# Shorter secant step in the top-k threshold search, and expert one-hots built directly from integer indices

A Trainium2 kernel in raw Bass, reviewed for correctness before it was run.

## The reference

~~~python
import numpy as np
import jax
import jax.numpy as jnp
def _softmax(x, axis=-1):
    return jax.nn.softmax(x, axis=axis)
def _gelu(x):
    return jax.nn.gelu(x, approximate=True)
def _silu(x):
    return jax.nn.silu(x)
def _sigmoid(x):
    return jax.nn.sigmoid(x)
def _layernorm(x, axis=-1, eps=1e-05):
    m = jnp.mean(x, axis=axis, keepdims=True)
    v = jnp.var(x, axis=axis, keepdims=True)
    return (x - m) / jnp.sqrt(v + eps)
def _scatter_add(tgt, idx, src, axis=0):
    return tgt.at[idx].add(src)
def _segment_sum(src, seg, n):
    return jax.ops.segment_sum(src, seg, n)
kernel_name = 'mk_xattn_ffn_d1_seqx_r4_555d32'
def setup_inputs(seed: int=0):
    np.random.seed(seed)
    _w = jnp.asarray
    def _rec_inputs():
        import jax
        import jax.numpy as jnp
        _rk = jax.random.key(seed)
        x = 0.5 + 0.2887 * jax.random.normal(jax.random.fold_in(_rk, 1), (4, 512, 512), jnp.float32)
        _lenS = 512 - jax.random.randint(jax.random.fold_in(_rk, 7), (4,), 0, max(1, 512 // 4) + 1, jnp.int32)
        _lenS2 = 512 - jax.random.randint(jax.random.fold_in(_rk, 8), (4,), 0, max(1, 512 // 4) + 1, jnp.int32)
        _ctx_512P = jax.random.normal(jax.random.fold_in(_rk, 11), (4, 16, 128), jnp.float32)
        _ctx_512c = jax.random.dirichlet(jax.random.fold_in(_rk, 511), 0.3 * jnp.ones((16,), jnp.float32), (4, 512))
        _ctx_512t = jnp.einsum('bsk,bkd->bsd', _ctx_512c, _ctx_512P)
        _ctx_512t = _ctx_512t * jax.lax.rsqrt(jnp.mean(jnp.square(_ctx_512t)) + 1e-12) * 0.953939
        ctx_512 = -0.000392918 + 0.999932 * (_ctx_512t + 0.3 * jax.random.normal(jax.random.fold_in(_rk, 611), (4, 512, 128), jnp.float32))
        return (x, ctx_512)
    x, ctx_512 = _rec_inputs()
    def _L0_xattn_setup():
        import jax, jax.numpy as jnp
        import numpy as np
        B, N, D = (16, 512, 128)
        H = 4
        TOP_K_RATIO = 0.3
        key = jax.random.key(seed)
        k1, k2, k3, k4 = jax.random.split(key, 4)
        h = jax.random.normal(k1, (B, N, D), dtype=jnp.float32)
        adj_raw = jax.random.uniform(k2, (B, N, N), dtype=jnp.float32)
        lim = 1.0 / np.sqrt(D)
        Wq = jax.random.uniform(k3, (D, D), minval=-lim, maxval=lim, dtype=jnp.float32)
        Wk = jax.random.uniform(k4, (D, D), minval=-lim, maxval=lim, dtype=jnp.float32)
        gamma_raw = jnp.float32(-0.85)
        return {'h': h, 'adj_raw': adj_raw, 'Wq': Wq, 'Wk': Wk, 'gamma_raw': gamma_raw}
    _L0_xattn_all = _L0_xattn_setup()
    _L0_xattn_in = {k: v for k, v in _L0_xattn_all.items() if k in ('Wq', 'Wk', 'gamma_raw')}
    del _L0_xattn_all
    def _L0_ffn_setup():
        import jax, jax.numpy as jnp
        import numpy as np
        BS, SLEN, DIM = (2, 512, 512)
        HIDDEN = 352
        E = 8
        TOP_K = 2
        ROUTE_SCALE = 1.0
        def _grouped_swiglu(xr, w1, w2, w3, group_sizes):
            xb = xr.astype(jnp.bfloat16)
            w1t = jnp.swapaxes(w1, 1, 2).astype(jnp.bfloat16)
            w3t = jnp.swapaxes(w3, 1, 2).astype(jnp.bfloat16)
            w2t = jnp.swapaxes(w2, 1, 2).astype(jnp.bfloat16)
            h = jax.nn.silu(jax.lax.ragged_dot(xb, w1t, group_sizes))
            h = h * jax.lax.ragged_dot(xb, w3t, group_sizes)
            return jax.lax.ragged_dot(h, w2t, group_sizes).astype(xr.dtype)
        key = jax.random.key(seed)
        ks = jax.random.split(key, 9)
        s = 0.02
        return {'x': jax.random.normal(ks[0], (BS, SLEN, DIM), jnp.float32), 'gate_w': jax.random.normal(ks[1], (E, DIM), jnp.float32) * s, 'w1': jax.random.normal(ks[2], (E, HIDDEN, DIM), jnp.float32) * s, 'w2': jax.random.normal(ks[3], (E, DIM, HIDDEN), jnp.float32) * s, 'w3': jax.random.normal(ks[4], (E, HIDDEN, DIM), jnp.float32) * s, 'sw1': jax.random.normal(ks[5], (HIDDEN, DIM), jnp.float32) * s, 'sw2': jax.random.normal(ks[6], (DIM, HIDDEN), jnp.float32) * s, 'sw3': jax.random.normal(ks[7], (HIDDEN, DIM), jnp.float32) * s, 'expert_bias': jnp.zeros((E,), jnp.float32)}
    _L0_ffn_all = _L0_ffn_setup()
    _L0_ffn_in = {k: v for k, v in _L0_ffn_all.items() if k in ('gate_w', 'w1', 'w2', 'w3', 'sw1', 'sw2', 'sw3', 'expert_bias')}
    del _L0_ffn_all
    return {'x': x, 'ctx_512': ctx_512, 'L0_xattn_Wq': _L0_xattn_in['Wq'], 'L0_xattn_Wk': _L0_xattn_in['Wk'], 'L0_xattn_gamma_raw': _L0_xattn_in['gamma_raw'], 'L0_ffn_gate_w': _L0_ffn_in['gate_w'], 'L0_ffn_w1': _L0_ffn_in['w1'], 'L0_ffn_w2': _L0_ffn_in['w2'], 'L0_ffn_w3': _L0_ffn_in['w3'], 'L0_ffn_sw1': _L0_ffn_in['sw1'], 'L0_ffn_sw2': _L0_ffn_in['sw2'], 'L0_ffn_sw3': _L0_ffn_in['sw3'], 'L0_ffn_expert_bias': _L0_ffn_in['expert_bias']}
def reference(x, ctx_512, L0_xattn_Wq, L0_xattn_Wk, L0_xattn_gamma_raw, L0_ffn_gate_w, L0_ffn_w1, L0_ffn_w2, L0_ffn_w3, L0_ffn_sw1, L0_ffn_sw2, L0_ffn_sw3, L0_ffn_expert_bias):
    import jax
    import jax.numpy as jnp
    def _L0_xattn_ref(h, adj_raw, Wq, Wk, gamma_raw):
        import jax, jax.numpy as jnp
        import numpy as np
        B, N, D = (16, 512, 128)
        H = 4
        TOP_K_RATIO = 0.3
        b, n, dm = h.shape
        d = dm // H
        Q = (h @ Wq.T).reshape(b, n, H, d).transpose(0, 2, 1, 3)
        K = (h @ Wk.T).reshape(b, n, H, d).transpose(0, 2, 1, 3)
        sim = jnp.einsum('bhnd,bhmd->bnm', Q, K) / (jnp.sqrt(jnp.float32(d)) * H)
        k = max(1, int(n * TOP_K_RATIO))
        topk_vals = jax.lax.top_k(sim, k)[0]
        threshold = topk_vals[:, :, -1:]
        sparse_mask = (sim >= threshold).astype(sim.dtype)
        A_learned = jax.nn.sigmoid(sim) * sparse_mask
        A_learned = (A_learned + jnp.swapaxes(A_learned, -1, -2)) * 0.5
        gamma = jax.nn.sigmoid(gamma_raw)
        return (1.0 - gamma) * adj_raw + gamma * A_learned
    def _L0_ffn_ref(x, gate_w, w1, w2, w3, sw1, sw2, sw3, expert_bias):
        import jax, jax.numpy as jnp
        import numpy as np
        BS, SLEN, DIM = (2, 512, 512)
        HIDDEN = 352
        E = 8
        TOP_K = 2
        ROUTE_SCALE = 1.0
        def _grouped_swiglu(xr, w1, w2, w3, group_sizes):
            xb = xr.astype(jnp.bfloat16)
            w1t = jnp.swapaxes(w1, 1, 2).astype(jnp.bfloat16)
            w3t = jnp.swapaxes(w3, 1, 2).astype(jnp.bfloat16)
            w2t = jnp.swapaxes(w2, 1, 2).astype(jnp.bfloat16)
            h = jax.nn.silu(jax.lax.ragged_dot(xb, w1t, group_sizes))
            h = h * jax.lax.ragged_dot(xb, w3t, group_sizes)
            return jax.lax.ragged_dot(h, w2t, group_sizes).astype(xr.dtype)
        bs, slen, dim = x.shape
        xt = x.reshape(bs * slen, dim)
        scores = jax.nn.sigmoid((xt @ gate_w.T).astype(jnp.float32))
        _, sel = jax.lax.top_k(scores + expert_bias[None, :], TOP_K)
        top_scores = jnp.take_along_axis(scores, sel, axis=1) * ROUTE_SCALE
        sel_flat = sel.reshape(-1)
        num_tokens_per_expert = jnp.zeros((E,), jnp.int32).at[sel_flat].add(1)
        order = jnp.argsort(sel_flat, stable=True)
        scores_sorted = top_scores.reshape(-1)[order].astype(x.dtype)
        tok_idx = order // TOP_K
        routed_in = xt[tok_idx] * scores_sorted[:, None]
        routed_out = _grouped_swiglu(routed_in, w1, w2, w3, num_tokens_per_expert)
        shared = jax.nn.silu(xt @ sw1.T) * (xt @ sw3.T) @ sw2.T
        out = shared.at[tok_idx].add(routed_out)
        return out.reshape(bs, slen, dim)
    x = x + _L0_xattn_ref(ctx_512, _layernorm(x, axis=-1), L0_xattn_Wq, L0_xattn_Wk, L0_xattn_gamma_raw)
    x = x + _L0_ffn_ref(_layernorm(x, axis=-1), L0_ffn_gate_w, L0_ffn_w1, L0_ffn_w2, L0_ffn_w3, L0_ffn_sw1, L0_ffn_sw2, L0_ffn_sw3, L0_ffn_expert_bias)
    return x
_drawn_inputs = setup_inputs
def setup_inputs(seed=0):
    import zlib
    import numpy as np
    out = dict(_drawn_inputs(seed))
    spreads = {'L0_ffn_expert_bias': (0.0, 0.535)}
    factors = {'L0_ffn_gate_w': 3.914, 'L0_ffn_w1': 3.094, 'L0_ffn_w2': 3.071, 'L0_ffn_w3': 3.077}
    for name, (base, spread) in spreads.items():
        noise = np.random.default_rng([zlib.crc32(name.encode()), seed]).standard_normal(out[name].shape)
        drawn = base * np.exp(spread * noise) if base else spread * noise
        out[name] = jnp.asarray(drawn.astype(out[name].dtype))
    for name, factor in factors.items():
        out[name] = (out[name] * factor).astype(out[name].dtype)
    return out
~~~

## The kernel before

This version passed the check below.

Parts that the change does not touch are left out, as marked.

~~~python
from contextlib import ExitStack
import concourse.bass as bass
from concourse import mybir
ALU = mybir.AluOpType
ACT = mybir.ActivationFunctionType
AX = mybir.AxisListType
F32 = mybir.dt.float32
BF16 = mybir.dt.bfloat16
U32 = mybir.dt.uint32
I32 = mybir.dt.int32
P = 128
NB = 4
N = 512
D = 512
DC = 128
TOK = NB * N
TB = N // P
NT = NB * TB
DK = D // P
E = 8
HID = 352
HC = [(c, min(P, HID - c)) for c in range(0, HID, P)]
NH = len(HC)
TOPK_ATT = int(N * 0.3)
ROUNDS = (TOPK_ATT - 1) // 8
SIM_SCALE = 1.0 / (32.0 ** 0.5 * 4.0)
EPS = 1e-5
NEG = -3.0e38
GUESS = (0.35, 0.52, 0.70)
AIM = float(TOPK_ATT - 4)
LEAST, MOST = float(TOPK_ATT - 8), float(TOPK_ATT - 1)
SLOTS = 2
REGION = TOK + P
U = 4
V = 8
ROWS_DVE = 3
OUT_BANK = (6, 4, 5, 0)
LAST_BANK = (6, 4, 5, 1)
ID = 2
NR = -(-(TOK * SLOTS // P + E - 1) // V) * V
IDLE = NR - TOK * SLOTS // P
ROWS = E * REGION + IDLE * P
NPAD = E + IDLE
def xattn_moe_kernel(nc, x, ctxT, wqT, wkT, gamma, gate_wT, w1T, w3T, w2T, sw1T, sw3T, sw2T, bias, out):
    xs_dram = nc.dram_tensor("xs_sorted", (ROWS, D + ID), BF16, kind="Internal").ap()
    ro_dram = nc.dram_tensor("routed_out", (TOK * SLOTS + NPAD * P, D), BF16, kind="Internal").ap()
    with ExitStack() as ctx:
        def sb(name, shape, dt=F32):
            return ctx.enter_context(nc.sbuf_tensor(name, shape, dt))
        def sem(name):
            return ctx.enter_context(nc.semaphore(name))
        bank = [ctx.enter_context(nc.psum_tensor(f"bank{i}", [P, 512], F32)) for i in range(8)]
        wq = sb("wq", [P, P])
        wk = sb("wk", [P, P])
        gw = sb("gw", [P, DK, E])
        shared_w = sb("shared_w", [P, 2 * DK * HID + NH * D])
        sw1 = shared_w[:, 0:DK * HID].rearrange("p (c h) -> p c h", c=DK)
        sw3 = shared_w[:, DK * HID:2 * DK * HID].rearrange("p (c h) -> p c h", c=DK)
        sw2 = shared_w[:, 2 * DK * HID:].rearrange("p (c d) -> p c d", c=NH)
        ew1 = sb("ew1", [P, E, DK * HID], BF16)
        ew3 = sb("ew3", [P, E, DK * HID], BF16)
        ew2 = sb("ew2", [P, E, NH * D], BF16)
        xr = sb("xr", [P, NT, D])
        hT = sb("hT", [P, 2, N])
        qT = sb("qT", [P, N])
        kT = sb("kT", [P, N])
        S = sb("S", [P, 2, TB, N])
        A = sb("A", [P, TB, N])
        y = sb("y", [P, TB, D])
        yT = sb("yT", [P, 2, DK, N])
        work = sb("work", [P, TB, N])
        junk = work[:, :, 0:N // 2].bitcast(BF16)
        junka = sb("junka", [P, N], BF16)
        sil = sb("sil", [P, 2, N])
        hsh = sb("hsh", [P, NH, N])
        xs = sb("xs", [P, 2, SLOTS, D + ID], BF16)
        zrow = sb("zrow", [P, D + ID * NPAD], BF16)
        ids = sb("ids", [P, NT, SLOTS], U32)
        rid = sb("rid", [P, V], U32)
        ident = sb("ident", [P, P])
        identb = sb("identb", [P, P], BF16)
        before = sb("before", [P, P], BF16)
        onesb = sb("onesb", [P, P], BF16)
        iota8 = sb("iota8", [P, E])
        iotap = sb("iotap", [P, 1])
        ebase = sb("ebase", [P, E])
        tri8 = sb("tri8", [P, E, E])
        k128 = sb("k128", [P, TOK // P])
        tnum = sb("tnum", [1, NR])
        mhalf = sb("mhalf", [P, TB])
        gam = sb("gam", [P, 4])
        bn = sb("bn", [P, TB, 6])
        mv = sb("mv", [P, NT, 2])
        ve = sb("ve", [P, NT])
        rs = sb("rs", [P, NT])
        cfa = sb("cfa", [P, NT])
        cfb = sb("cfb", [P, NT])
        bn2 = sb("bn2", [P, TB, 6])
        mv2 = sb("mv2", [P, TB, 2])
        ve2 = sb("ve2", [P, TB])
        rs2 = sb("rs2", [P, TB])
        nm2 = sb("nm2", [P, TB])
        m8 = sb("m8", [P, TB, 8])
        bns = sb("bns", [P, TB, 6])
        mvs = sb("mvs", [P, TB, 2])
        sds = sb("sds", [P, TB])
        half = sb("half", [P, TB])
        pt2 = sb("pt2", [P, 2, 3, 2, TB])
        ntg = sb("ntg", [P, 2, 3, TB])
        sgn = sb("sgn", [P, 2, 3, TB])
        over = sb("over", [P, 2, TB], U32)
        under = sb("under", [P, 2, TB], U32)
        den = sb("den", [P, TB])
        num = sb("num", [P, TB])
        dlt = sb("dlt", [P, TB])
        found = sb("found", [P, 1])
        need = sb("need", [P, TB])
        pick = sb("pick", [P, TB, 8])
        thr = sb("thr", [P, TB])
        flag = sb("flag", [1, 1], I32)
        onef = sb("onef", [P, 1])
        s8 = sb("s8", [P, 8])
        biasb = sb("biasb", [P, E])
        scT = sb("scT", [E, N])
        sc = sb("sc", [P, TB, E])
        scb = sb("scb", [P, TB, E])
        top = sb("top", [P, TB, 8])
        topi = sb("topi", [P, TB, 8], U32)
        topf = sb("topf", [P, TB, SLOTS])
        oh = sb("oh", [P, SLOTS, TB, E])
        tmp8 = sb("tmp8", [P, SLOTS, TB, E])
        gate = sb("gate", [P, SLOTS, TB])
        Mb = sb("Mb", [P, TB, E], BF16)
        pos = sb("pos", [P, TB, E])
        posf = sb("posf", [P, SLOTS, TB])
        posu = sb("posu", [P, NT, SLOTS], U32)
        carry = sb("carry", [P, E])
        padf = sb("padf", [P, E])
        padu = sb("padu", [P, E], U32)
        cnt = sb("cnt", [P, E])
        gt = sb("gt", [P, E, TOK // P])
        ntl = sb("ntl", [P, E])
        cumm = sb("cumm", [P, E, E])
        cum = sb("cum", [P, E])
        cmp = hT[0:1, 0, 0:NR * E].rearrange("p (t e) -> p t e", e=E)
        cmn = hT[0:1, 1, 0:NR * E].rearrange("p (t e) -> p t e", e=E)
        et = sb("et", [1, NR])
        cprev = sb("cprev", [1, NR])
        ete = sb("ete", [1, NR])
        rowf = sb("rowf", [1, NR])
        place8 = sb("place8", [1, V])
        word = sb("word", [1, NR // V])
        used_tiles = sb("used_tiles", [1, 1], I32)
        words = sb("words", [1, NR // V], I32)
        rowtab = sb("rowtab", [1, NR], I32)
        def bf(v, shape_from, **kw):
            return v.bitcast(BF16).rearrange(shape_from, **kw)
        xin = S[:, 0, :, :].bitcast(BF16)[:, :, 0:D + ID]
        osb = bf(S[:, 1, 0:2, :].rearrange("p a n -> p (a n)"), "p (u d) -> p u d", u=U)
        back = [bf(v, "p (t k d) -> p t k d", t=NT // 2, k=SLOTS)
                for v in (yT[:, :, :, :].rearrange("p a c n -> p (a c n)"), shared_w[:, 0:NT // 2 * SLOTS * D // 2])]
        xT = bf(S[:, 1, 2, :], "p (u c t) -> p u c t", u=2, c=DK)
        rsil = A[:, 0:2, 0:HID]
        rh = bf(A[:, 2, 0:NH * P], "p (u h) -> p u h", u=2)
        rhT = bf(A[:, 3, 0:NH * P // 2], "p (c t) -> p c t", c=NH)
        qkw_in = sem("qkw_in")
        ctx_in = [sem(f"ctx_in{b}") for b in range(NB)]
        x_in = [sem(f"x_in{b}") for b in range(NB)]
        small_in = sem("small_in")
        shared_in = sem("shared_in")
        experts_in = sem("experts_in")
        const_base = sem("const_base")
        consts = sem("consts")
        const_dve = sem("const_dve")
        gamma_tanh = sem("gamma_tanh")
        gamma_set = sem("gamma_set")
        tanh_done = sem("tanh_done")
        qk_mm = sem("qk_mm")
        qk_sb = sem("qk_sb")
        sim_mm = sem("sim_mm")
        sim_sb = sem("sim_sb")
        sig_done = sem("sig_done")
        masked = sem("masked")
        var_s = sem("var_s")
        std_s = sem("std_s")
        guesses = sem("guesses")
        signs = sem("signs")
        found_done = sem("found_done")
        window_mask = sem("window_mask")
        window_sum = sem("window_sum")
        flag_mm = sem("flag_mm")
        var1 = sem("var1")
        rstd1 = sem("rstd1")
        coef1 = sem("coef1")
        xln = sem("xln")
        v_dve = sem("v_dve")
        v_pool = sem("v_pool")
        at_mm = sem("at_mm")
        x2_done = sem("x2_done")
        var2 = sem("var2")
        rstd2 = sem("rstd2")
        coef2 = sem("coef2")
        y_done = sem("y_done")
        yt_mm = sem("yt_mm")
        yt_sb = sem("yt_sb")
        logit_mm = sem("logit_mm")
        score_done = sem("score_done")
        score_mm = sem("score_mm")
        gates = sem("gates")
        sel_done = sem("sel_done")
        rank_mm = sem("rank_mm")
        pos_done = sem("pos_done")
        xs_done = sem("xs_done")
        scat = [sem(f"scat{i}") for i in range(2 * SLOTS)]
        zero_set = sem("zero_set")
        id_set = sem("id_set")
        idle_zeroed = sem("idle_zeroed")
        pad_idx = sem("pad_idx")
        pad_out = sem("pad_out")
        tables = sem("tables")
        g_mm = sem("g_mm")
        u_mm = sem("u_mm")
        sil_done = sem("sil_done")
        hsh_done = sem("hsh_done")
        so_mm = sem("so_mm")
        so_add = sem("so_add")
        xin_in = [sem(f"xin_in{i}") for i in range(U)]
        rx_mm = sem("rx_mm")
        rx_sb = sem("rx_sb")
        rg_mm = sem("rg_mm")
        ru_mm = sem("ru_mm")
        rs_done = sem("rs_done")
        rh_done = sem("rh_done")
        rt_mm = sem("rt_mm")
        rt_sb = sem("rt_sb")
        ro_mm = sem("ro_mm")
# ... lines 237 to 247 left out
        def _(sp):
# ... lines 249 to 251 left out
            sp.dma_start(xr[:, 0:TB, :], x_v[:, 0:TB, :]).then_inc(x_in[0], 16)
            sp.dma_start(gam[:, 0:1], gamma.to_broadcast([P, 1])).then_inc(small_in, 16)
            sp.dma_start(biasb[:, :], bias.to_broadcast([P, E])).then_inc(small_in, 16)
            sp.dma_start(gw[:, :, :], gate_wT).then_inc(small_in, 16)
            sp.dma_start(hT[:, 1, :], ctxT[:, N:2 * N]).then_inc(ctx_in[1], 16)
# ... lines 257 to 299 left out
        def _(pool):
# ... lines 301 to 359 left out
            for b in range(NB):
# ... lines 361 to 367 left out
                for i in range(TB):
# ... lines 369 to 372 left out
                    for k in range(SLOTS):
# ... lines 374 to 376 left out
                        g_.indirect_dma_start(
                            xs_dram, bass.IndirectOffsetOnAxis(posu[:, g, k:k + 1], 0),
                            xs[:, g % 2, k, :], None).then_inc(scat[g % 2 * SLOTS + k], 16)
            pool.wait_ge(zero_set, 3)
            pool.wait_ge(pad_idx, 1)
            for e in range(E):
                g_.indirect_dma_start(xs_dram, bass.IndirectOffsetOnAxis(padu[:, e:e + 1], 0),
                                      zrow[:, ID * e:ID * e + D + ID], None).then_inc(pad_out, 16)
            for t in range(NR):
                pool.wait_ge(ro_sb, t + 1)
                g_.indirect_dma_start(ro_dram, bass.IndirectOffsetOnAxis(rid[:, t % V:t % V + 1], 0),
                                      osb[:, t % U, :], None).then_inc(ro_out[t % U], 16)
        @block.scalar
        def _(act):
# ... lines 391 to 521 left out
        def _(pe):
# ... lines 523 to 680 left out
                pe.wait_ge(rx_sb, t + 1)
                if not first or u >= 2:
                    pe.wait_ge(rs_done, t - 1)
                up(e, ew1, bank[u % 2], u).then_inc(rg_mm, 1)
                if not first or u >= 1:
                    pe.wait_ge(rh_done, t)
                    if not first or u >= 2:
                        pe.wait_ge(rt_sb, t - 1)
                    turn_h(u - 1)
                if not last:
                    turn_x(it, u + 1)
                if first and u == 0:
                    pe.wait_ge(so_add, NT)
                up(e, ew3, bank[4 + u % 2], u).then_inc(ru_mm, 1)
                if not first or u >= 1:
                    pe.wait_ge(rt_sb, t)
                    if not first or u >= 2:
                        pe.wait_ge(ro_sb, t - 1)
                    down(e1)
            before_last = pe.alloc_register("last_expert")
            def turn(it, first=False, last=False):
                e1 = None if first else pe.snap(before_last, min_val=0, max_val=E - 1)
                for u, e in enumerate(experts()):
                    step(it, u, e1, e, first=first, last=last and u == V - 1)
                    e1 = e
                pe.reg_alu(before_last, words_of[0], 3 * (V - 1), ALU.logical_shift_right)
                for j in range(NR // V - 1):
                    pe.reg_mov(words_of[j], words_of[j + 1])
            pe.wait_ge(tables, 1)
            for j, w in enumerate(words_of):
                pe.reg_load(w, words[0:1, j:j + 1])
            shared_out(NB - 1, (0, 1, 2))
            turn_x(0, 0)
            shared_out(NB - 1, (3,))
            pe.wait_ge(experts_in, 16 * E * (2 + NH))
            pe.wait_ge(const_dve, 2)
            turn(0, first=True)
            with pe.Fori(1, NR // V - 1) as it:
                turn(it)
            turn(NR // V - 1, last=True)
            t = NR
            pe.wait_ge(rh_done, t)
            pe.wait_ge(rt_sb, t - 1)
            turn_h(V - 1)
            pe.wait_ge(rt_sb, t)
            pe.wait_ge(ro_sb, t - 1)
            down(pe.snap(before_last, min_val=0, max_val=E - 1))
            pe.wait_ge(rs_done, NR)
            for g in range(NT):
                pe.wait_ge(back_in[g // 2], 16)
                if g >= 4:
                    pe.wait_ge(comb, g - 3)
                for k in range(SLOTS):
                    mm = nc.tensor.matmul(bank[g % 4][:, :], identb[:, :], back[g // (NT // 2)][:, g % (NT // 2), k, :],
                                          start=(k == 0), stop=(k == SLOTS - 1))
                mm.then_inc(sum_mm, 1)
        @block.vector
        def _(dve):
            steps = [0]
            def mark(ins):
                steps[0] += 1
                return ins.then_inc(dve_step, 1)
            def settle():
                dve.wait_ge(dve_step, steps[0])
            v_ = nc.vector
            def stats1(b):
                dve.wait_ge(x_in[b], 16)
                o = slice(b * TB, (b + 1) * TB)
                for i in range(TB):
                    mark(v_.bn_stats(bn[:, i, :], xr[:, b * TB + i, :]))
                settle()
                for i in range(TB):
                    mark(v_.bn_aggr(mv[:, b * TB + i, :], bn[:, i, :]))
                settle()
                v_.tensor_scalar(ve[:, o], mv[:, o, 1], EPS, None, ALU.add).then_inc(var1, 1)
            def coefficients1(b):
                dve.wait_ge(rstd1, b + 1)
                o = slice(b * TB, (b + 1) * TB)
                mark(v_.tensor_scalar(cfa[:, o], rs[:, o], gam[:, 2:3], None, ALU.mult))
                settle()
                mark(v_.scalar_tensor_tensor(cfb[:, o], cfa[:, o], -1.0, mv[:, o, 0], ALU.mult, ALU.mult))
                settle()
                v_.tensor_scalar(cfa[:, o], cfa[:, o], 1.0, None, ALU.add).then_inc(coef1, 1)
            def search_start(b):
                for i in range(TB):
                    dve.wait_ge(sim_sb, b * TB + i + 1)
                    mark(v_.bn_stats(bns[:, i, :], S[:, b % 2, i, :]))
                settle()
                for i in range(TB - 1):
                    mark(v_.bn_aggr(mvs[:, i, :], bns[:, i, :]))
                v_.bn_aggr(mvs[:, TB - 1, :], bns[:, TB - 1, :]).then_inc(var_s, 1)
                settle()
            def first_guesses(b):
                dve.wait_ge(std_s, b + 1)
                for j, z in enumerate(GUESS):
                    mark(v_.scalar_tensor_tensor(pt2[:, b % 2, j, 0, :], sds[:, :], z, mvs[:, :, 0], ALU.mult, ALU.add))
                settle()
                v_.tensor_scalar(ntg[:, b % 2, :, :], pt2[:, b % 2, :, 0, :], -1.0, None, ALU.mult).then_inc(guesses, 1)
            def narrow(b):
                mid = pt2[:, b % 2, 1, 1:2, :].to_broadcast([P, 2, TB])
                mark(v_.tensor_scalar(over[:, :, :], mid, AIM, None, ALU.is_gt))
                mark(v_.tensor_scalar(under[:, :, :], mid, AIM, None, ALU.is_le))
                settle()
                mark(v_.copy_predicated(pt2[:, b % 2, 0, :, :], over[:, :, :], pt2[:, b % 2, 1, :, :]))
                mark(v_.copy_predicated(pt2[:, b % 2, 2, :, :], under[:, :, :], pt2[:, b % 2, 1, :, :]))
                settle()
            def secant(b):
                mark(v_.tensor_tensor(den[:, :], pt2[:, b % 2, 0, 1, :], pt2[:, b % 2, 2, 1, :], ALU.subtract))
                mark(v_.tensor_tensor(dlt[:, :], pt2[:, b % 2, 2, 0, :], pt2[:, b % 2, 0, 0, :], ALU.subtract))
                settle()
                mark(v_.tensor_scalar(den[:, :], den[:, :], 1.0, None, ALU.max))
                settle()
                mark(v_.reciprocal(den[:, :], den[:, :]))
                mark(v_.scalar_tensor_tensor(num[:, :], pt2[:, b % 2, 0, 1, :], AIM, dlt[:, :], ALU.subtract, ALU.mult))
                settle()
                mark(v_.tensor_tensor(num[:, :], num[:, :], den[:, :], ALU.mult))
                settle()
                mark(v_.tensor_tensor(pt2[:, b % 2, 1, 0, :], num[:, :], pt2[:, b % 2, 0, 0, :], ALU.add))
                settle()
            def count(b, j=1):
                for i in range(TB):
                    mark(v_.tensor_scalar(junk[:, i, :], S[:, b % 2, i, :], pt2[:, b % 2, j, 0, i:i + 1], None, ALU.is_ge,
                                          op1=ALU.add, accum_out=pt2[:, b % 2, j, 1, i:i + 1]))
                settle()
            def search_first(b):
                dve.wait_ge(signs, (3 * b + 2) * TB)
                j = 1 if b == 0 else 0
                mark(v_.tensor_scalar(pt2[:, b % 2, j:3, 1, :], sgn[:, b % 2, j:3, :], 0.5, N / 2.0, ALU.mult, ALU.add))
                settle()
                narrow(b)
                secant(b)
            def search_step(b, last):
                count(b)
                narrow(b)
                if not last:
                    secant(b)
            def search_end(b):
                mark(v_.tensor_scalar(over[:, :, :], pt2[:, b % 2, 2, 1:2, :].to_broadcast([P, 2, TB]), LEAST, None, ALU.is_lt))
                settle()
                mark(v_.copy_predicated(pt2[:, b % 2, 2, :, :], over[:, :, :], pt2[:, b % 2, 0, :, :]))
                settle()
                mark(v_.tensor_scalar(need[:, :], pt2[:, b % 2, 2, 1, :], -1.0, MOST, ALU.mult, ALU.add))
                settle()
                mark(v_.tensor_tensor(pick[:, :, :], iota8[:, :].rearrange("p (t e) -> p t e", t=1).to_broadcast([P, TB, E]),
                                      need[:, :].rearrange("p (t e) -> p t e", e=1).to_broadcast([P, TB, E]), ALU.is_equal))
                settle()
                v_.tensor_reduce(found[:, :], pick[:, :, :].rearrange("p t e -> p (t e)"), AX.X, ALU.add).then_inc(found_done, 1)
            def windows_mask(b):
                if b >= 1:
                    dve.wait_ge(window_sum, b * TB)
                for i in range(TB):
                    v_.tensor_scalar(work[:, i, :], S[:, b % 2, i, :], pt2[:, b % 2, 2, 0, i:i + 1], NEG,
                                     ALU.is_ge, ALU.mult).then_inc(window_mask, 1)
            def windows_max(b):
                for i in range(TB):
                    dve.wait_ge(window_sum, b * TB + i + 1)
                    mark(v_.max(m8[:, i, :], work[:, i, :]))
                settle()
            def threshold(b):
                dve.wait_ge(found_done, b + 1)
                mark(v_.tensor_tensor(pick[:, :, :], pick[:, :, :], m8[:, :, :], ALU.mult))
                settle()
                mark(v_.tensor_reduce(thr[:, :], pick[:, :, :], AX.X, ALU.add))
                settle()
            def threshold_by_rounds(b):
                dve.wait_ge(flag_mm, b + 1)
                mark(v_.tensor_copy(flag[:, :], bank[7][0:1, 2 * TB * E + E:2 * TB * E + E + 1]))
                settle()
                done = dve.value_load(flag[0:1, 0:1], min_val=0, max_val=P * TB)
                w = work[:, 0, :]
                with dve.If(done < P * TB):
                    with dve.Fori(0, TB) as i:
                        dve.drain()
                        v_.tensor_copy(w, S[:, b % 2, :, :].rearrange("p t n -> p (t n)")[:, bass.ds(i * N, N)])
                        dve.drain()
                        with dve.Fori(0, ROUNDS) as _:
                            v_.max(s8[:, :], w)
                            dve.drain()
                            v_.match_replace(w, s8[:, :], w, NEG)
                            dve.drain()
                        v_.max(s8[:, :], w)
                        dve.drain()
                        q = (TOPK_ATT - 1) % 8
                        v_.tensor_copy(thr[:, bass.ds(i, 1)], s8[:, q:q + 1])
                        dve.drain()
                with dve.Else():
                    dve.nop()
            def mask(b):
                for i in range(TB):
                    dve.wait_ge(sig_done, b * TB + i + 1)
                    v_.scalar_tensor_tensor(A[:, i, :], S[:, b % 2, i, :], thr[:, i:i + 1], A[:, i, :],
                                            ALU.is_ge, ALU.mult).then_inc(masked, 1)
            def residual_rows(b):
                for i in range(ROWS_DVE):
                    g = b * TB + i
                    dve.wait_ge(masked, g + 1)
                    dve.wait_ge(xln, g + 1)
                    v_.tensor_tensor(xr[:, g, :], A[:, i, :], xr[:, g, :], ALU.add).then_inc(v_dve, 1)
            def residual_columns(b):
                for i in range(TB):
                    g = b * TB + i
                    dve.wait_ge(at_mm, g + 1)
                    if i < ROWS_DVE:
                        dve.wait_ge(v_dve, b * ROWS_DVE + i + 1)
                    else:
                        dve.wait_ge(v_pool, b * (TB - ROWS_DVE) + i - ROWS_DVE + 1)
                    v_.tensor_tensor(xr[:, g, :], bank[2 + i % 2][:, :], xr[:, g, :], ALU.add).then_inc(x2_done, 1)
                for i in range(TB):
                    dve.wait_ge(x2_done, b * TB + i + 1)
                    mark(v_.bn_stats(bn2[:, i, :], xr[:, b * TB + i, :]))
                settle()
                for i in range(TB):
                    mark(v_.bn_aggr(mv2[:, i, :], bn2[:, i, :]))
                settle()
                v_.tensor_scalar(ve2[:, :], mv2[:, :, 1], EPS, None, ALU.add).then_inc(var2, 1)
            def coefficients2(b):
                dve.wait_ge(rstd2, b + 1)
                v_.scalar_tensor_tensor(nm2[:, :], rs2[:, :], -1.0, mv2[:, :, 0], ALU.mult, ALU.mult).then_inc(coef2, 1)
            def route(b):
                dve.wait_ge(score_mm, b + 1)
                mark(v_.tensor_scalar(sc[:, :, :], bank[7][:, 0:TB * E].rearrange("p (t e) -> p t e", e=E), 0.5, 0.5, ALU.mult, ALU.add))
                settle()
                bc = biasb[:, :].rearrange("p (t e) -> p t e", t=1).to_broadcast([P, TB, E])
                mark(v_.tensor_tensor(scb[:, :, :], sc[:, :, :], bc, ALU.add))
                settle()
                for i in range(TB):
                    mark(v_.max(top[:, i, :], scb[:, i, :]))
                settle()
                for i in range(TB):
                    mark(v_.max_index(topi[:, i, :], top[:, i, :], scb[:, i, :]))
                settle()
                mark(v_.tensor_copy(topf[:, :, :], topi[:, :, 0:SLOTS]))
                settle()
                io = iota8[:, :].rearrange("p (t e) -> p t e", t=1).to_broadcast([P, TB, E])
                for k in range(SLOTS):
                    mark(v_.tensor_tensor(oh[:, k, :, :], io, topf[:, :, k:k + 1].to_broadcast([P, TB, E]), ALU.is_equal))
                settle()
                if b >= 1:
                    dve.wait_ge(xs_done, b * TB * SLOTS)
                v_.tensor_tensor(Mb[:, :, :], oh[:, 0, :, :], oh[:, 1, :, :], ALU.add).then_inc(sel_done, 1)
                for k in range(SLOTS):
                    mark(v_.tensor_tensor(tmp8[:, k, :, :], oh[:, k, :, :], sc[:, :, :], ALU.mult))
                settle()
                v_.tensor_reduce(gate[:, :, :].rearrange("p k t -> p (k t)"),
                                 tmp8[:, :, :, :].rearrange("p k t e -> p (k t) e"), AX.X, ALU.add).then_inc(gates, 1)
            def place(b):
                dve.wait_ge(rank_mm, b + 1)
                dve.wait_ge(gates, b + 1)
                o = TB * E
                cb = carry[:, :].rearrange("p (t e) -> p t e", t=1).to_broadcast([P, TB, E])
                mark(v_.tensor_tensor(pos[:, :, :], bank[7][:, o:2 * o].rearrange("p (t e) -> p t e", e=E), cb, ALU.add))
                settle()
                for k in range(SLOTS):
                    mark(v_.tensor_tensor(tmp8[:, k, :, :], oh[:, k, :, :], pos[:, :, :], ALU.mult))
                mark(v_.tensor_tensor(carry[:, :], carry[:, :], bank[7][:, 2 * o:2 * o + E], ALU.add))
                settle()
                mark(v_.tensor_reduce(posf[:, :, :], tmp8[:, :, :, :], AX.X, ALU.add))
                settle()
                v_.tensor_copy(posu[:, b * TB:(b + 1) * TB, :].rearrange("p t k -> p k t"), posf[:, :, :]).then_inc(pos_done, 1)
            def mult_shared(b, c):
                n, hn = b * NH + c, HC[c][1]
                dve.wait_ge(sil_done, n + 1)
                dve.wait_ge(u_mm, n + 1)
                if b >= 1:
                    dve.wait_ge(so_mm, b * TB)
                v_.tensor_tensor(hsh[0:hn, c, :], sil[0:hn, n % 2, :], bank[5][0:hn, :], ALU.mult).then_inc(hsh_done, 1)
            def add_shared(b, tiles=range(TB)):
                for i in tiles:
                    g = b * TB + i
                    dve.wait_ge(so_mm, g + 1)
                    v_.tensor_tensor(xr[:, g, :], xr[:, g, :], bank[(LAST_BANK if b == NB - 1 else OUT_BANK)[i]][:, :],
                                     ALU.add).then_inc(so_add, 1)
            def make_tables():
                mark(v_.tensor_scalar(padf[:, :], carry[:, :], iotap[:, 0:1], None, ALU.add))
                mark(v_.tensor_tensor(cnt[:, :], carry[:, :], ebase[:, :], ALU.subtract))
                settle()
                v_.tensor_copy(padu[:, :], padf[:, :]).then_inc(pad_idx, 1)
                KT = TOK // P
                mark(v_.tensor_tensor(gt[:, :, :], cnt[:, :].rearrange("p (e k) -> p e k", k=1).to_broadcast([P, E, KT]),
                                      k128[:, :].rearrange("p (e k) -> p e k", e=1).to_broadcast([P, E, KT]), ALU.is_gt))
                settle()
                mark(v_.tensor_reduce(ntl[:, :], gt[:, :, :], AX.X, ALU.add))
                settle()
                mark(v_.tensor_tensor(cumm[:, :, :], tri8[:, :, :],
                                      ntl[:, :].rearrange("p (e f) -> p e f", e=1).to_broadcast([P, E, E]), ALU.mult))
                settle()
                mark(v_.tensor_reduce(cum[:, :], cumm[:, :, :], AX.X, ALU.add))
                settle()
                mark(v_.tensor_tensor(cmp[:, :, :], tnum[:, :].rearrange("p (t e) -> p t e", e=1).to_broadcast([1, NR, E]),
                                      cum[0:1, :].rearrange("p (t e) -> p t e", t=1).to_broadcast([1, NR, E]), ALU.is_ge))
                settle()
                mark(v_.tensor_tensor(cmn[:, :, :], cmp[:, :, :],
                                      ntl[0:1, :].rearrange("p (t e) -> p t e", t=1).to_broadcast([1, NR, E]), ALU.mult))
                mark(v_.tensor_reduce(et[:, :], cmp[:, :, :], AX.X, ALU.add))
                settle()
                mark(v_.tensor_reduce(cprev[:, :], cmn[:, :, :], AX.X, ALU.add))
                mark(v_.tensor_scalar(ete[:, :], et[:, :], float(E - 1), None, ALU.min))
                settle()
                mark(v_.tensor_tensor(cprev[:, :], tnum[:, :], cprev[:, :], ALU.subtract))
                mark(v_.tensor_scalar(et[:, :], et[:, :], float(REGION), None, ALU.mult))
                mark(v_.tensor_tensor(ete[:, :].rearrange("p (j u) -> p j u", u=V), ete[:, :].rearrange("p (j u) -> p j u", u=V),
                                      place8[:, :].rearrange("p (j u) -> p j u", j=1).to_broadcast([1, NR // V, V]), ALU.mult))
                settle()
                mark(v_.scalar_tensor_tensor(rowf[:, :], cprev[:, :], float(P), et[:, :], ALU.mult, ALU.add))
                mark(v_.tensor_reduce(word[:, :], ete[:, :].rearrange("p (j u) -> p j u", u=V), AX.X, ALU.add))
                settle()
                mark(v_.tensor_copy(words[:, :], word[:, :]))
                mark(v_.tensor_copy(used_tiles[:, :], cum[0:1, E - 1:E]))
                settle()
                v_.tensor_copy(rowtab[:, :], rowf[:, :]).then_inc(tables, 1)
            dve.wait_ge(gamma_tanh, 1)
            mark(v_.tensor_scalar(gam[:, 2:3], gam[:, 1:2], -0.5, 0.5, ALU.mult, ALU.add))
            v_.tensor_scalar(gam[:, 3:4], gam[:, 1:2], 0.125, 0.125, ALU.mult, ALU.add).then_inc(gamma_set, 1)
            dve.wait_ge(consts, 12 + V)
            mark(v_.tensor_copy(carry[:, :], ebase[:, :]))
            v_.tensor_copy(identb[:, :], ident[:, :]).then_inc(const_dve, 1)
            settle()
            search_start(0)
            first_guesses(0)
            count(0, 0)
            stats1(0)
            coefficients1(0)
            search_first(0)
            search_step(0, False)
            search_start(1)
            search_step(0, False)
            first_guesses(1)
            search_step(0, True)
            search_end(0)
            windows_mask(0)
            stats1(1)
            windows_max(0)
            coefficients1(1)
            for b in range(NB):
                threshold(b)
                threshold_by_rounds(b)
                mask(b)
                residual_rows(b)
                if b >= 1:
                    mult_shared(b - 1, 2)
                residual_columns(b)
                if b + 1 < NB:
                    search_first(b + 1)
# ... lines 1024 to 1061 left out
            def out_h(t):
                dve.wait_ge(rt_mm, t + 1)
                v_.tensor_copy(rhT[:, :, :].rearrange("p c t -> p (c t)"),
                               bank[7][:, :].bitcast(BF16)[:, 0:NH * P]).then_inc(rt_sb, 1)
            def mult(t, u):
                dve.wait_ge(rs_done, t + 1)
                dve.wait_ge(ru_mm, t + 1)
                v_.tensor_tensor(rh[:, u % 2, 0:HID], rsil[:, u % 2, :], bank[4 + u % 2][:, 0:HID], ALU.mult).then_inc(rh_done, 1)
            def step(it, u, first=False, last=False):
                t = it * V + u
# ... lines 1072 to 1083 left out
                if not first or u >= 2:
                    dve.wait_ge(rt_mm, t - 1)
                mult(t, u)
            add_shared(NB - 1, (0, 1, 2))
            out_x(0, 0)
# ... lines 1089 to 1101 left out
def kernel(x, ctx_512, L0_xattn_Wq, L0_xattn_Wk, L0_xattn_gamma_raw, L0_ffn_gate_w, L0_ffn_w1, L0_ffn_w2, L0_ffn_w3,
# ... lines 1103 to 1124 left out
    args = [nc.dram_tensor(name, a.shape, mybir.dt.from_np(a.dtype), kind="ExternalInput").ap()
            for name, a in arrays.items()]
    out = nc.dram_tensor("out", (TOK, D), F32, kind="ExternalOutput").ap()
# ... lines 1128 to 1131 left out
~~~

## The change

The change shortens two chains of small VectorE instructions. In the threshold search, one subtraction now yields both the threshold difference and the count difference between the two bracket ends. The reciprocal is taken straight from that result, and the new point is found by subtracting from the low end. In routing, the one-hot comparison reads the uint32 indices from `max_index` directly, so the float copy `topf` and its wait disappear.

~~~diff
--- before.py
+++ after.py
@@ -111,9 +111,9 @@
         over = sb("over", [P, 2, TB], U32)
         under = sb("under", [P, 2, TB], U32)
         den = sb("den", [P, TB])
         num = sb("num", [P, TB])
-        dlt = sb("dlt", [P, TB])
+        span = sb("span", [P, 2, TB])
         found = sb("found", [P, 1])
         need = sb("need", [P, TB])
         pick = sb("pick", [P, TB, 8])
         thr = sb("thr", [P, TB])
@@ -125,9 +125,8 @@
         sc = sb("sc", [P, TB, E])
         scb = sb("scb", [P, TB, E])
         top = sb("top", [P, TB, 8])
         topi = sb("topi", [P, TB, 8], U32)
-        topf = sb("topf", [P, TB, SLOTS])
         oh = sb("oh", [P, SLOTS, TB, E])
         tmp8 = sb("tmp8", [P, SLOTS, TB, E])
         gate = sb("gate", [P, SLOTS, TB])
         Mb = sb("Mb", [P, TB, E], BF16)
@@ -784,19 +783,17 @@
                 mark(v_.copy_predicated(pt2[:, b % 2, 0, :, :], over[:, :, :], pt2[:, b % 2, 1, :, :]))
                 mark(v_.copy_predicated(pt2[:, b % 2, 2, :, :], under[:, :, :], pt2[:, b % 2, 1, :, :]))
                 settle()
             def secant(b):
-                mark(v_.tensor_tensor(den[:, :], pt2[:, b % 2, 0, 1, :], pt2[:, b % 2, 2, 1, :], ALU.subtract))
-                mark(v_.tensor_tensor(dlt[:, :], pt2[:, b % 2, 2, 0, :], pt2[:, b % 2, 0, 0, :], ALU.subtract))
-                settle()
-                mark(v_.tensor_scalar(den[:, :], den[:, :], 1.0, None, ALU.max))
-                settle()
-                mark(v_.reciprocal(den[:, :], den[:, :]))
-                mark(v_.scalar_tensor_tensor(num[:, :], pt2[:, b % 2, 0, 1, :], AIM, dlt[:, :], ALU.subtract, ALU.mult))
+                lo, hi, mid = (pt2[:, b % 2, j, :, :] for j in (0, 2, 1))
+                mark(v_.tensor_tensor(span[:, :, :], lo, hi, ALU.subtract))
+                settle()
+                mark(v_.reciprocal(den[:, :], span[:, 1, :]))
+                mark(v_.scalar_tensor_tensor(num[:, :], lo[:, 1, :], AIM, span[:, 0, :], ALU.subtract, ALU.mult))
                 settle()
                 mark(v_.tensor_tensor(num[:, :], num[:, :], den[:, :], ALU.mult))
                 settle()
-                mark(v_.tensor_tensor(pt2[:, b % 2, 1, 0, :], num[:, :], pt2[:, b % 2, 0, 0, :], ALU.add))
+                mark(v_.tensor_tensor(mid[:, 0, :], lo[:, 0, :], num[:, :], ALU.subtract))
                 settle()
             def count(b, j=1):
                 for i in range(TB):
                     mark(v_.tensor_scalar(junk[:, i, :], S[:, b % 2, i, :], pt2[:, b % 2, j, 0, i:i + 1], None, ALU.is_ge,
@@ -908,13 +905,11 @@
                 settle()
                 for i in range(TB):
                     mark(v_.max_index(topi[:, i, :], top[:, i, :], scb[:, i, :]))
                 settle()
-                mark(v_.tensor_copy(topf[:, :, :], topi[:, :, 0:SLOTS]))
-                settle()
                 io = iota8[:, :].rearrange("p (t e) -> p t e", t=1).to_broadcast([P, TB, E])
                 for k in range(SLOTS):
-                    mark(v_.tensor_tensor(oh[:, k, :, :], io, topf[:, :, k:k + 1].to_broadcast([P, TB, E]), ALU.is_equal))
+                    mark(v_.tensor_tensor(oh[:, k, :, :], io, topi[:, :, k:k + 1].to_broadcast([P, TB, E]), ALU.is_equal))
                 settle()
                 if b >= 1:
                     dve.wait_ge(xs_done, b * TB * SLOTS)
                 v_.tensor_tensor(Mb[:, :, :], oh[:, 0, :, :], oh[:, 1, :, :], ALU.add).then_inc(sel_done, 1)
~~~

## The check

The check is the build for the chip, then a run in the instruction-level simulator with its race detector on. The run must end, and the outputs must be finite and agree with the reference within bounds. The ways it can end:

A. it passes
B. a data race: two accesses to the same memory (SBUF, PSUM or DRAM) that nothing orders, a PSUM bank conflict among them
C. a semaphore race: a wait that different increments can meet, or an increment or clear that is not ordered with a wait and can change what the wait sees
D. deadlock or hang: instructions wait on each other for ever, whether the build finds the cycle, the simulator stops, or the run times out
E. NaN or inf turns up in an output or on the way
F. wrong values: finite, but they differ from the reference by more than the check allows
G. a read of memory that was never written or still holds another tile's data, or an access out of bounds
H. the build refuses the kernel: no space, an operand or instruction that the hardware rules do not allow, or a check of the builder such as low-precision accumulation
I. the chip stops the program with an error

## The review, before the run

**Secant algebra.** `lo`, `hi` and `mid` are `[P, 2, TB]` views of `pt2`: row 0 is the threshold, row 1 the count. `span` holds lo−hi for both. The new point is lo_t − (lo_c−AIM)(lo_t−hi_t)/(lo_c−hi_c). The old code added the same quantity with the threshold difference reversed, so the sign is right. Only `mid[:, 0, :]` is written, and `count` fills row 1 afterwards.

**Ordering.** `span` is written, marked and settled before `reciprocal` and `scalar_tensor_tensor` read it. Those two write different tensors and are settled before the product, which is settled before the last subtraction. The final `settle()` covers `mid` before `count`. `span` belongs to VectorE alone, and its readers are settled before the next trip writes it. `mark` and `settle` share one counter, so fewer steps cannot unbalance a wait. No cross-engine semaphore changes.

**Routing.** `topi` is settled after `max_index`, then read by both one-hot instructions, then settled. The next batch overwrites it much later on the same engine. The comparison now mixes float32 `iota8` with uint32 `topi`. The Trainium skill's VectorE page says integer operands are converted to fp32 and are exact below 2^24; the indices are 0 to 7. The slice `topi[:, :, k:k + 1]` has stride 8 and broadcasts to `[P, TB, E]`, as `topf` did with stride 2.

**Space.** `span` takes 16 bytes per partition more than `dlt`; removing `topf` frees 32. No shown code still names `dlt` or `topf`.

**Least trusted place: the missing `max(den, 1.0)`.** `narrow` moves lo when the count is above AIM = 149 and moves hi when it is at most 149. A row that starts bracketed therefore always has lo_c above 149 and hi_c ≤ 149. With whole counts the denominator is at least 1, and the clamp was idle for such rows.

An unbracketed row is different. If lo_c is exactly 149 at z = 0.35, the first secant returns lo_t and counts 149, and hi becomes lo. The second secant then computes 1/0 = inf and 0·inf = NaN. If lo_c is 148, the extrapolated point may also count 148, giving inf. On the upper side, a hi_c of 150 at z = 0.70 can do the same.

For near-normal rows the three guesses count about 186, 154 and 124 of 512. The context mixes 16 prototypes with sparse weights, so rows are skewed. A rough estimate puts the standard deviation of lo_c near 10 to 11, so 149 lies more than three deviations out. That is on the order of one unbracketed row in 2048. Only some of those hit equal counts, since a mid count above lo_c but at most 149 leaves a nonzero negative denominator.

**If it does happen.** A NaN or +inf threshold should count 0. hi then takes it, and `search_end` replaces hi with lo because 0 < LEAST. A lo of −inf counts 512; if that becomes the chosen end, `need` is −360, `found` falls short, and `threshold_by_rounds` recomputes every row. Outputs should therefore stay finite and correct. The exposure is a simulator that rejects a non-finite intermediate.

For rows with a negative denominator, true division replaces a clamp to 1. That changes only the next trial point. Acceptance still needs a count from 145 to 152, and the fallback remains, so wrong values are unlikely.

The zero denominator is a real lost guard, but it needs a rare coincidence in fixed input data. The rest of the change is closed by the code.

A 0.64, B 0.02, C 0.01, D 0.01, E 0.23, F 0.03, G 0.01, H 0.04, I 0.01

Forecast: A

## The result

The version produced NaN or inf.

~~~text
NonfiniteError: den has 2 nonfinite elements, 0.390625%
~~~

## The repair

A later version passed the same check. Against the failing version:

~~~diff
--- before.py
+++ after.py
@@ -106,19 +106,19 @@
         sds = sb("sds", [P, TB])
         half = sb("half", [P, TB])
         pt2 = sb("pt2", [P, 2, 3, 2, TB])
         ntg = sb("ntg", [P, 2, 3, TB])
         sgn = sb("sgn", [P, 2, 3, TB])
         over = sb("over", [P, 2, TB], U32)
         under = sb("under", [P, 2, TB], U32)
         den = sb("den", [P, TB])
         num = sb("num", [P, TB])
-        span = sb("span", [P, 2, TB])
+        dlt = sb("dlt", [P, TB])
         found = sb("found", [P, 1])
         need = sb("need", [P, TB])
         pick = sb("pick", [P, TB, 8])
         thr = sb("thr", [P, TB])
         flag = sb("flag", [1, 1], I32)
         onef = sb("onef", [P, 1])
         s8 = sb("s8", [P, 8])
         biasb = sb("biasb", [P, E])
         scT = sb("scT", [E, N])
@@ -779,22 +779,23 @@
                 mid = pt2[:, b % 2, 1, 1:2, :].to_broadcast([P, 2, TB])
                 mark(v_.tensor_scalar(over[:, :, :], mid, AIM, None, ALU.is_gt))
                 mark(v_.tensor_scalar(under[:, :, :], mid, AIM, None, ALU.is_le))
                 settle()
                 mark(v_.copy_predicated(pt2[:, b % 2, 0, :, :], over[:, :, :], pt2[:, b % 2, 1, :, :]))
                 mark(v_.copy_predicated(pt2[:, b % 2, 2, :, :], under[:, :, :], pt2[:, b % 2, 1, :, :]))
                 settle()
             def secant(b):
                 lo, hi, mid = (pt2[:, b % 2, j, :, :] for j in (0, 2, 1))
-                mark(v_.tensor_tensor(span[:, :, :], lo, hi, ALU.subtract))
-                settle()
-                mark(v_.reciprocal(den[:, :], span[:, 1, :]))
-                mark(v_.scalar_tensor_tensor(num[:, :], lo[:, 1, :], AIM, span[:, 0, :], ALU.subtract, ALU.mult))
+                mark(v_.tensor_tensor(dlt[:, :], lo[:, 0, :], hi[:, 0, :], ALU.subtract))
+                mark(v_.scalar_tensor_tensor(den[:, :], lo[:, 1, :], 0.25, hi[:, 1, :], ALU.add, ALU.subtract))
+                settle()
+                mark(v_.reciprocal(den[:, :], den[:, :]))
+                mark(v_.scalar_tensor_tensor(num[:, :], lo[:, 1, :], AIM, dlt[:, :], ALU.subtract, ALU.mult))
                 settle()
                 mark(v_.tensor_tensor(num[:, :], num[:, :], den[:, :], ALU.mult))
                 settle()
                 mark(v_.tensor_tensor(mid[:, 0, :], lo[:, 0, :], num[:, :], ALU.subtract))
                 settle()
             def count(b, j=1):
                 for i in range(TB):
                     mark(v_.tensor_scalar(junk[:, i, :], S[:, b % 2, i, :], pt2[:, b % 2, j, 0, i:i + 1], None, ALU.is_ge,
                                           op1=ALU.add, accum_out=pt2[:, b % 2, j, 1, i:i + 1]))
~~~

## Why

The fault is the reciprocal of a count difference that nothing keeps away from zero in rows that do not start bracketed:

`mark(v_.tensor_tensor(span[:, :, :], lo, hi, ALU.subtract))`

`mark(v_.reciprocal(den[:, :], span[:, 1, :]))`

Row 1 of `span` is the low end's count minus the high end's count. The earlier version ran `v_.tensor_scalar(den[:, :], den[:, :], 1.0, None, ALU.max)` before its reciprocal, so its divisor was never below 1. The change deleted that line and put no other bound in its place.

`narrow` keeps the two counts apart only for a row whose two ends really bracket `AIM`, which is 153 − 4 = 149. A count above 149 replaces the low end and a count of at most 149 replaces the high end. If the low guess already counts 149 or fewer, or the high guess counts 150 or more, nothing keeps the ends different.

One route can be traced step by step. Suppose a row's low end counts exactly 149.
- The `narrow` in `search_first` moves the high end to the middle guess.
- The first `secant` multiplies `lo[:, 1, :] - AIM` = 0 by the threshold difference. As long as the high end's count is not 149 too, the step is 0 and the new threshold equals the low one.
- The next `count` gives 149 again, and `narrow` copies that point into the high end. Both rows of `span` are now 0.
- The second `secant` takes the reciprocal of 0.

A low end of 148 whose extrapolated point also counts 148 ends the same way, as does the mirror case on the high side.

`den` is `[P, TB]`, 128 × 4 = 512 elements. Two of 512 is the 0.390625% of the message. The tool names `den`, the output of the reciprocal, rather than `span` or `num`. That fits a zero divisor and not a bad value arriving from earlier.

The curing line of the repair is `v_.scalar_tensor_tensor(den[:, :], lo[:, 1, :], 0.25, hi[:, 1, :], ALU.add, ALU.subtract)`. Counts made by `count` are whole numbers. Those made from `sgn` are 0.5·`sgn` + 256, which are multiples of one half if `sgn` holds whole-number sums; the instruction that fills it is not printed. Their difference plus 0.25 is then at least 0.25 in magnitude, so the reciprocal is at most 4 in magnitude.

On that condition this cures the arithmetic for every row rather than silencing the check. In the 149 case the row stays at a threshold that counts 149, inside `LEAST` = 145 to `MOST` = 152, and is accepted. Negative differences still pass through, and the step is slightly biased by the 0.25.

Replacing `span` with `dlt` is bookkeeping: the count difference now has its own instruction, so the joint subtraction is not needed. The final subtraction in `secant` and the direct use of `topi` in `route` are untouched by the repair. Both stand in the version that passed.

The evidence does not show which batch, trip or rows held the two zeros, nor which route led there. It also does not show what the final outputs would have been had the run continued.

## On a chip

Harm on a chip is not settled: nothing shown says what VectorE's reciprocal returns for zero, or how it compares against a NaN threshold. By the code alone (not run), a bad point that counts 0 would become the high end, and `search_end` would replace it with the low end because 0 is below `LEAST`. `threshold_by_rounds` stands behind that for rows still not accepted, so the outputs might come out right and only the checker object.

## The review in hindsight

The review named the cause: it put least trust in "the missing `max(den, 1.0)`" and worked the 149 case through to 1/0. It then gave E 0.23 and forecast A.

The step that went wrong is "That is on the order of one unbracketed row in 2048. Only some of those hit equal counts". The spread "near 10 to 11" was a rough estimate for rows the review itself called skewed; it was never worked out from the inputs. That guess was used to rate as rare a division by zero the code allows.

The code was enough to show that a zero divisor is reachable; whether the fixed inputs reach it needed the rows' counts, which the review only estimated. The deleted `max` was the only bound on the divisor that held for every row. `narrow` bounds the counts only for bracketed rows, and nothing forces the three `GUESS` points to bracket. There are four batches of 512 rows, 2048 in all, and batch 0's rows go through three secants (the later batches' steps are partly left out of the print), so one coincidence suffices.

The review also reasoned that outputs "should therefore stay finite and correct", and rightly named the remaining exposure as a simulator that rejects a non-finite intermediate. That is what happened: the tool stopped on the intermediate `den`, so recovery further down was no protection. Its findings on ordering and on the integer one-hots agree with the later passing run.

## What to carry to other kernels

When a change deletes a clamp before a reciprocal, show from the update rules that the divisor cannot be zero for any row, including rows whose starting points do not bracket the target. If that cannot be shown, count it as reachable rather than rare. A later fallback does not help when the simulator stops on a nonfinite intermediate. An offset that falls between grid points, as the repair's 0.25 does against whole or half counts, can take the place of the clamp; check that every operand really lies on the grid, that the sum is exact in its dtype, and that the altered and possibly negative quotient is acceptable downstream.
